# A change to a kernel

A Trainium2 kernel in raw Bass. Each change is traced through the code before it is run; then its result is given, and at the end why.

## The kernel

This version passes the check below. Parts that the changes do not touch are left out, as marked.

~~~python
from contextlib import ExitStack
import concourse.bass as bass
from concourse import mybir
F32 = mybir.dt.float32
F32R = mybir.dt.float32r
I32 = mybir.dt.int32
ALU = mybir.AluOpType
ACT = mybir.ActivationFunctionType
AX = mybir.AxisListType
P = 128
QB = 16
EXP_LN = "natural_log_exp_and_others"
# ... lines 13 to 27 left out
    def plus(self, d):
        return Step(self.q + (self.p + d) // 4, (self.p + d) % 4) if (self.p + d) // 4 else Step(self.q, self.p + d)
    def exists(self, count):
        return not isinstance(self.q, int) or 0 <= 4 * self.q + self.p < count
    def named(self):
        return not isinstance(self.q, int) or self.q >= 0
    def at(self, per, off):
        return self.q * (4 * per) + (self.p * per + off)
    def of_parity(self):
        return self.q * 2 + (self.p // 2 + 1)
class Quant:
    def __init__(self, sems, small, t, m):
        self.scaled, self.normed, self.rounded, self.quantised = sems
# ... lines 41 to 98 left out
    def scale_back(self, pool, out, width, n):
        _, scale, _, t, _ = self.buffers(n, width)
# ... lines 101 to 107 stand in the diff
    CL, NS, NR = ssm_d.shape[2], (ssm_d.shape[1] - 1) // 2, ssm_d.shape[1]
    NT = CL // P
    CUT = 6 * P
    WIDE = max(H, CUT)
    def sb(name, shape, dt=F32):
        return ctx.enter_context(nc.sbuf_tensor(name, shape, dt))
    def psum(name, shape):
        return ctx.enter_context(nc.psum_tensor(name, shape, F32))
    def sem(name):
        return ctx.enter_context(nc.semaphore(name))
# ... lines 118 to 124 left out
    x0 = sb("w_x0", [P, KH, CL])
    w_ip = [sb(f"w_ip{p}", [P, KH, P]) for p in range(2)]
    xb = [sb(f"w_xb{p}", [P, KC - 1 + CL]) for p in range(2)]
    xc = [sb(f"w_xc{p}", [P, CL]) for p in range(4)]
    w_x, bias, halo = sb("w_wx", [P, ND, NR]), sb("w_bias", [P, ND]), sb("w_halo", [P, ND, KC - 1])
# ... lines 130 to 132 left out
    turned = [psum(f"w_turned{p}", [P, 4, P]) for p in range(4)]
    ip, cv, ssm = [psum(f"w_ip_bank{p}", [P, CL]) for p in range(2)], psum("w_cv_bank", [P, CL]), psum("w_ssm_bank", [P, CL])
# ... lines 135 to 138 left out
    normed, quantised = q_sems[1], q_sems[3]
    w_turned, w_hi, w_lo = sem("w_turned"), sem("w_hi"), sem("w_lo")
    taps_loaded, diag_set, diag_stored = sem("taps_loaded"), sem("diag_set"), [sem(f"diag_stored{p}") for p in range(4)]
    xt_loaded, ln_vec, half_set, rstd_ready = sem("w_xt_loaded"), sem("w_ln_vec"), sem("w_half_set"), sem("w_rstd_ready")
    x0_turned, x0_copied = sem("w_x0_turned"), sem("w_x0_copied")
    ip_loaded, ip_done, ip_copied = [sem(f"w_ip_loaded{p}") for p in range(2)], sem("w_ip_done"), sem("w_ip_copied")
    cv_done, cv_copied, xc_ready = sem("w_cv_done"), sem("w_cv_copied"), sem("w_xc_ready")
    xc_stored = [sem(f"w_xc_stored{p}") for p in range(4)]
    small_loaded, ssm_done, ssm_copied, ends_stored = (
        sem(f"w_{n}") for n in ("small_loaded", "ssm_done", "ssm_copied", "ends_stored"))
# ... lines 149 to 160 left out
    UNITS = {"turn": 1, "ip": KH, "cv": KC, "ssm": 1}
# ... lines 162 to 186 left out
    def _(sp):
        def store_diag(i):
            sp.wait_ge(diag_set, KC * (i + 1))
            sp.dma_start(tap_d[i], diag[i % 4][:, :, :]).then_inc(diag_stored[i % 4], 16)
        def load_ip(i):
            if i >= 2:
                sp.wait_ge(ip_done, i - 1)
            sp.dma_start(w_ip[i % 2][:, :, :],
                         W_in.rearrange("(k p) n -> p k n", p=P)[:, :, i * P:(i + 1) * P]).then_inc(ip_loaded[i % 2], 16)
        def store_xc(i):
# ... lines 197 to 202 stand in the diff
            for to, a, b in ((NS, 0, NS), (0, NS, 2 * NS), (2 * NS, 2 * NS, NR)):
                sp.dma_start(ssm_d[0, to:to + b - a, :], ssm_sb[a:b, :]).then_inc(ends_stored, 16)
# ... lines 205 to 229 left out
        for i in range(ND):
            if groups[made_at["cv", i]][0] + 7 >= len(steps):
                store_xc(i)
        store_ends()
# ... lines 234 to 240 stand in the diff
        for s in range(len(steps) + 1):
            if s < len(steps):
                width = steps[s][1]
                if s >= 2:
                    pool.wait_ge(quantised, s - 1)
# ... lines 246 to 257 left out
        _, _, dest, col, off = steps[s]
# ... lines 259 to 342 left out
        for task in ended[len(groups) - 1]:
            copy_out(*task)
    @block.tensor
    def _(pe):
# ... lines 347 to 378 left out
        for g, (s, b, nb) in enumerate(groups):
            pe.wait_ge(quantised, s + 1)
            if g >= 4:
                pe.wait_ge(w_lo, g - 3)
            for k in range(nb):
                last = nc.tensor.transpose(turned[g % 4][:, k, :], wq[s % 2][:, (b + k) * P:(b + k + 1) * P],
                                           ident[:, :])
# ... lines 386 to 397 stand in the diff
    def sb(name, shape, dt=F32):
        return ctx.enter_context(nc.sbuf_tensor(name, shape, dt))
    def psum(name, shape):
        return ctx.enter_context(nc.psum_tensor(name, shape, F32))
    def sem(name):
        return ctx.enter_context(nc.semaphore(name))
    xt = [sb(f"xt{p}", [P, H]) for p in range(2)]
    xn, xq = sb("xn", [P, H]), sb("xq", [P, H])
# ... lines 406 to 412 stand in the diff
    h_small, h_m = sb("h_small", [P, 3, I // QB]), sb("h_m", [P, I])
    hqt = [sb(f"hqt{s}", [P, NI, P], F32R) for s in range(2)]
    rt = [sb(f"rt{p}", [P, H]) for p in range(2)]
    gate = [psum(f"gate{p}", [P, 512]) for p in range(2)]
    up = [psum(f"up{p}", [P, 512]) for p in range(2)]
    turn = [psum(f"turn{p}", [P, 4, P]) for p in range(2)]
    down = [psum(f"down{p}", [P, 512]) for p in range(2)]
    half_set = sem("half_set")
# ... lines 421 to 428 stand in the diff
    res_stored, rt_loaded = ([sem(f"{s}{p}") for p in range(2)] for s in ("res_stored", "rt_loaded"))
    q_x = Quant(qx_sems, [q_small], [xq], [q_m])
# ... lines 431 to 438 left out
        for i in range(TILES - 4, TILES + lag):
            part(Step.number(i))
# ... lines 441 to 448 stand in the diff
    @block.sync
    def _(sp):
        def part(t):
            ahead, turned, done, due = t.plus(2), t.plus(1), t.plus(-3), t.plus(-1)
            if ahead.exists(TILES):
                if t.exists(TILES):
                    sp.wait_ge(ln_vec, t.at(4, 4))
                sp.dma_start(xt[ahead.p % 2][:, :], rows(x, ahead)).then_inc(x_loaded[ahead.p % 2], 16)
            if done.exists(TILES):
                sp.wait_ge(res_ready, done.at(1, 1))
                sp.dma_start(rows(res, done), rt[done.p % 2][:, :]).then_inc(res_stored[done.p % 2], 16)
            if due.exists(TILES):
                if due.plus(-2).exists(TILES):
# ... lines 462 to 474 stand in the diff
    def _(dve):
        nc.vector.memset(half[:, :], -0.5).then_inc(half_set, 1)
        def norm(t):
            dve.wait_ge(x_loaded[t.p % 2], t.of_parity() * 16)
            nc.vector.bn_stats(stats[:, :], xt[t.p % 2][:, :]).then_inc(ln_vec, 1)
            dve.wait_ge(ln_vec, t.at(4, 1))
            nc.vector.memset(scrap[:, :], 0.0)
            nc.vector.bn_aggr(mv[:, :], stats[:, :]).then_inc(ln_vec, 1)
# ... lines 483 to 489 stand in the diff
                                    ALU.subtract, ALU.mult).then_inc(ln_vec, 1)
            dve.wait_ge(ln_vec, t.at(4, 4))
            q_x.scales(nc.vector, xn[:, :], H, t)
        def multiply(t, j):
            a, b = JS[j]
            bank = gu_bank(t, j)
# ... lines 496 to 500 left out
        def low_h(t, g):
            a, b = TG[g]
            dve.wait_ge(hq_hi, t.plus(-2).at(NT, g + 1))
            nc.vector.tensor_tensor(hqt[1][:, a:b, :], turn[turn_bank(t, g)][:, 0:b - a, :],
                                    hqt[0][:, a:b, :].bitcast(F32), ALU.subtract).then_inc(hq_lo, 1)
        def low_x(t):
# ... lines 507 to 513 stand in the diff
            has_h = t.plus(-2).exists(TILES)
            if done.exists(TILES):
                dve.wait_ge(rt_loaded[done.p % 2], done.of_parity() * 16)
                dve.wait_ge(down_done, done.at(1, 1))
# ... lines 518 to 543 left out
    def _(pool):
        pool.wait_ge(half_set, 1)
        def part(t):
            after, before = t.plus(1), t.plus(-1)
            if before.exists(TILES):
                q_h.normalise(nc.gpsimd, h[before.p][:, :], I, before)
            if after.exists(TILES):
# ... lines 551 to 557 stand in the diff
                q_h.scale_back(nc.gpsimd, h[before.p][:, :], I, before)
        over_tiles(pool, part, 1, 1)
    @block.scalar
    def _(act):
        def silu(t, j):
            a, b = JS[j]
            bank = gu_bank(t, j)
# ... lines 565 to 575 left out
        def part(t):
            after = t.plus(1)
# ... lines 578 to 583 left out
            if t.exists(TILES):
# ... lines 585 to 601 stand in the diff
    def _(pe):
# ... lines 603 to 608 left out
        def turn_blocks(bank, src, a, b):
            for k in range(a, b):
                last = nc.tensor.transpose(bank[:, k - a, :], src[:, k * P:(k + 1) * P], ident[:, :])
            return last
# ... lines 613 to 624 left out
        def turn_h(t, g):
            two = t.plus(-2)
            if g == 0:
# ... lines 628 to 646 stand in the diff
                gate_up(t, 0)
            if two.exists(TILES):
                turn_h(t, 0)
                turn_h(t, 1)
            if t.exists(TILES):
# ... lines 652 to 663 stand in the diff
                pe.wait_ge(hq_lo, two.at(NT, NT))
                split_product(down[two.p % 2][:, :], [
# ... lines 666 to 668 left out
class Chunk:
# ... lines 670 to 677 left out
    def plus(self, d):
        return Chunk(self.q, self.r + d)
    def exists(self, count):
        return not isinstance(self.q, int) or 0 <= self.c < count
    def at(self, per, off):
# ... lines 683 to 689 stand in the diff
    ND, GD, NT, KC = DI // P, 4, CL // P, conv_w.shape[2]
    NR = 2 * NS + 1
    GW = GD * P
    SLOTS = 2 * NS
    LAG = 5
    LT = NT - 1
    WEIGHED = (0, 1, 2, 3, 4, 6, 7, 8, 10, 11, 12, 13, 14, 15, 16, 17, 18, 19, 20, 21, 22, 23, 24, 25, 26, 28, 30, 31)
    LATE = 2
    assert ND == 2 * GD and NT == 4 and D == CL and GW == 512 and KC == 4
    def sb(name, shape, dt=F32):
        return ctx.enter_context(nc.sbuf_tensor(name, shape, dt))
    def psum(name, shape):
        return ctx.enter_context(nc.psum_tensor(name, shape, F32))
    def sem(name):
        return ctx.enter_context(nc.semaphore(name))
    w_in, w_out = sb("w_in", [P, KH, 2 * DI]), sb("w_out", [P, GD, D])
# ... lines 706 to 708 left out
    a_neg = sb("a_neg", [P, ND, NS])
# ... lines 710 to 715 stand in the diff
    dt = [sb(f"dt{g}", [P, GD, CL]) for g in range(2)]
    u = [sb(f"u{g}", [P, GD, CL]) for g in range(2)]
# ... lines 718 to 728 left out
    yt = [sb(f"yt{p}", [P, GD, P]) for p in range(2)]
# ... lines 730 to 732 left out
    ht = [psum(f"ht{p}", [P, GD, P]) for p in range(2)]
    mm = [psum(f"mm{p}", [P, 512]) for p in range(2)]
# ... lines 735 to 741 stand in the diff
    ct_done, ct_copied = sem("ct_done"), sem("ct_copied")
# ... lines 743 to 749 left out
    b_loaded, c_loaded = ([sem(f"{s}_loaded{p}") for p in range(4)] for s in "bc")
# ... lines 751 to 766 stand in the diff
        for unit in range(UNITS[part_[1]]):
            while room == 0 or place < part_[0]:
                place += 1
                room = (4 * (place + 1)) // 3 - (4 * place) // 3
# ... lines 771 to 777 stand in the diff
              21: [("ln", 1, 0), ("ln", 1, 1)], 23: [("add", 1, 0)], 26: [("ip", 3)], 29: [("cv", 2)],
              31: [("silu_xc", 0), ("silu_xc", 1)], 33: [("add", 1, 1)], 34: [("yt", 1, 2)], 37: [("cv", 3)],
# ... lines 780 to 784 left out
              87: [("z", 0, 3), ("silu_z", 0, 0), ("silu_z", 0, 1)], 92: [("ssm",), ("yt", 0, 0)],
              93: [("yt", 0, 1)], 97: [("abs", 0, 0), ("add", 0, 0)], 98: [("ct",), ("abs", 0, 1)],
# ... lines 787 to 803 stand in the diff
    add_no = {m: i for i, m in enumerate((k, t) for k in range(SLOTS) for t in range(NT)
# ... lines 805 to 808 left out
        return c.at(ADDS, max(i for (a, b), i in add_no.items() if b == t and a <= k) + 1)
# ... lines 810 to 814 left out
        return c.at(128, n - 2) if n >= 3 else c.at(128, (126, 127, 125)[n] + 1 - 128)
# ... lines 816 to 821 stand in the diff
            return c if g == 1 else c.plus(1)
        if what in ("wo", "yt", "y2", "silu_z", "add", "load", "store"):
            return c.plus(-1) if g == 1 else c
        return c
    def is_first(o):
        return isinstance(o.q, int) and o.c == 0
    def wait(eng, sem_, value):
        if not isinstance(value, int) or value > 0:
            eng.wait_ge(sem_, value)
# ... lines 831 to 838 left out
    def copied_out(c, task):
        what, args = task[1], task[2:]
        o = whose(c, what, args[0] if args else None)
        if what == "ip":
# ... lines 843 to 848 stand in the diff
    def token_rows(dram, c, t):
        start = c.at(CL, t * P)
        return dram[start:start + P, :] if isinstance(start, int) else dram[bass.ds(start, P), :]
    block = ctx.enter_context(nc.Block())
    @block.sync
    def _(sp):
        w_in_rows = W_in.rearrange("(k p) n -> p k n", p=P)
        def chunk_of(dram, c):
            return dram[c.c] if isinstance(c.q, int) else dram[bass.ds(c.c, 1)].rearrange("o p k t -> (o p) k t")
        def ssm_rows(c, a, b):
            return (ssm_d[c.c, a:b, :] if isinstance(c.q, int) else
                    ssm_d[bass.ds(c.c, 1), a:b, :].rearrange("o r t -> (o r) t"))
# ... lines 861 to 866 stand in the diff
            if k % 4 == 0 or k < 3:
                wait(sp, ssm_stored, c.at(16, 16))
            row = NS + k % NS
            sp.dma_start(b_rep[k % 4][:, :], ssm_rows(c, row, row + 1).broadcast_to([P, CL])).then_inc(b_loaded[k % 4], 16)
        def load_c(c, k):
            w, row = weigh_no[k], k % NS
# ... lines 873 to 875 left out
        def move(c, what, *args):
# ... lines 877 to 882 left out
            elif what == "w_out":
                g, = args
                o = c.plus(-g)
# ... lines 886 to 900 stand in the diff
                    wait(sp, u_ready, o.at(8, 0))
                    wait(sp, ssm_copied, o.at(1, 1))
# ... lines 903 to 913 left out
        def part(c):
            for k in range(SLOTS):
# ... lines 916 to 919 left out
                if k + 3 < SLOTS:
                    if c.exists(NC):
                        load_b(c, k + 3)
# ... lines 923 to 929 stand in the diff
        sp.dma_start(dt_rep[:, :], ssm_rows(c0, 2 * NS, NR).broadcast_to([P, CL])).then_inc(dt_rep_loaded, 16)
        sp.dma_start(dtb[:, :], dt_bias.rearrange("(k p) -> p k", p=P), allow_slow_non_contiguous=True).then_inc(dtb_loaded, 16)
# ... lines 932 to 934 left out
        for i in range(0, GD, 2):
            sp.dma_start(xc[:, i:i + 2, :], xc_d[:, i:i + 2, :]).then_inc(xc0_loaded[i // 2], 16)
        sp.dma_start(ssm_sb[:, :], ssm_rows(c0, 0, NR)).then_inc(ssm0_loaded, 16)
        for dest, src in ((dpar[:, :], D_param.rearrange("(k p) -> p k", p=P)),
                          (w_x_raw[:, :, :], W_x.rearrange("(k p) n -> p k n", p=P)),
                          (tap_bias[:, :], conv_b.rearrange("(k p) -> p k", p=P))):
# ... lines 941 to 947 stand in the diff
            load_taps(c1, i)
        sp.dma_start(xc[:, GD:ND, :], xc_d[:, GD:ND, :]).then_inc(xc0_loaded[2], 16)
        sp.dma_start(x_z[:, :, :], chunk_of(xnt, c0)).then_inc(x_z_loaded, 16)
        sp.dma_start(w_in[:, :, DI:2 * DI], w_in_rows[:, :, DI:2 * DI]).then_inc(w_in_z_loaded, 16)
        over_chunks(sp, part, 0)
        for p in range(2):
            sp.wait_ge(rt_stored[p], 64 * NC)
    @block.gpsimd
    def _(pool):
# ... lines 957 to 975 left out
        def extra(c, what, g, half):
            o = whose(c, what, g)
            if not o.exists(NC) or (what in ("sp", "du") and g == 0 and is_first(o)):
                return
            j = 2 * half
            two = slice(j, j + 2)
            if what == "y2":
                wait(pool, z_ready, o.at(4, 2 * g + half + 1))
                wait(pool, summed, sums(o, NS * g + NS - 1, j + 1))
                if half == LT // 2:
                    wait(pool, yw_added, o.at(2, g + 1))
                nc.gpsimd.tensor_tensor(sz[:, two, :], acc[g][:, two, :], sz[:, two, :], ALU.mult).then_inc(y2_ready, 2)
            elif what == "sp":
                wait(pool, sp_ops, o.at(16, 8 * g + 7 + half))
                wait(pool, relu_set, o.at(8, 4 * g + j + 2))
                nc.gpsimd.tensor_tensor(dt[g][:, two, :], dt[g][:, two, :], u[g][:, two, :], ALU.add).then_inc(dt_ready, 2)
            else:
                wait(pool, xc_ready, o.at(ND, GD * g + j + 2))
                if is_first(o):
                    pool.wait_ge(xc0_loaded[2], 16)
                wait(pool, dt_ready, o.at(8, 4 * g + j + 2))
                nc.gpsimd.tensor_tensor(u[g][:, two, :], dt[g][:, two, :], xc[:, GD * g + j:GD * g + j + 2, :],
                                        ALU.mult).then_inc(u_ready, 2)
        def part(c):
            for k in range(SLOTS):
                if c.exists(NC):
                    drive(c, k)
                done, m = (c, k - 2) if k >= 2 else (c.plus(-1), k + SLOTS - 2)
# ... lines 1004 to 1009 left out
    def _(act):
# ... lines 1011 to 1017 stand in the diff
                i = args[0]
                x, made = xb[i % 2], mm[bank_of("ip", i)]
                wait(act, cv_done, o.at(ND, i - 1))
                wait(act, ip_done, o.at(ND, i + 1))
                if o.second:
                    wait(act, halo_kept, o.in_firsts(ND, i + 1))
# ... lines 1024 to 1030 left out
            if what == "cv":
                i = args[0]
                if i % GD == 0:
# ... lines 1034 to 1036 left out
                    wait(act, ssm_done, o.at(1, 0))
                wait(act, cv_done, o.at(ND, i + 1))
                nc.scalar.activation(xc[:, i, :], mm[bank_of("cv", i)][:, :], ACT.Copy).then_inc(cv_copied, 1)
                return
            if what == "silu_xc":
# ... lines 1042 to 1047 stand in the diff
                    wait(act, ssm_stored, o.at(16, 0))
                    wait(act, ssm_done, o.at(1, 1))
                    nc.scalar.activation(ssm_sb[:, :], mm[bank_of("ssm")][0:NR, :], ACT.Copy).then_inc(ssm_copied, 1)
# ... lines 1051 to 1092 left out
            else:
                two = dt[g][:, 2 * t:2 * t + 2, :]
                if what == "exp":
                    wait(act, sp_ops, 4 * t + 2 if g == 0 and is_first(o) else o.at(16, 8 * g + 2 * t + 2))
                    nc.scalar.activation(two, two, ACT.Exp, scale=-1.0).then_inc(sp_ops, 1)
                else:
                    wait(act, sp_ops, 4 * t + 3 if g == 0 and is_first(o) else o.at(16, 8 * g + 5 + t))
                    nc.scalar.activation(two, two, ACT.Ln, bias=1.0).then_inc(sp_ops, 1)
        def keep_states(c, k):
# ... lines 1102 to 1108 stand in the diff
                nc.scalar.activation(d_diag[:, i, :], ident[:, :], ACT.Copy, scale=dpar[:, i:i + 1]).then_inc(d_set, 1)
        def first_steps():
            before = Chunk(0, -1)
# ... lines 1112 to 1117 left out
        def first_sums(n):
            before = Chunk(0, -1)
            if n == 0:
                act.wait_ge(small_loaded, 48)
# ... lines 1122 to 1130 stand in the diff
        def part(c):
            for n in range(4 * SLOTS):
                if c.exists(NC):
# ... lines 1134 to 1137 left out
                    nc.scalar.activation(decay[n % 3][:, :], dt[g][:, j, :], ACT.Exp,
                                         scale=a_neg[:, GD * g + j, s:s + 1]).then_inc(decay_ready, 1)
                if n % 4 == 3:
                    kept, k = (c, n // 4 - 1) if n >= 4 else (c.plus(-1), SLOTS - 1)
                    if kept.exists(NC) and not kept.second:
                        keep_states(kept, k)
                if isinstance(c.q, int) and c.c == 0:
                    first_sums(n)
                for what in ACT_AT.get(n, ()):
                    extra(c, *what)
                if any(what[0].startswith("silu") for what in ACT_AT.get(n, ())):
                    nc.scalar.preload_act_table_set(EXP_LN)
        over_chunks(act, part, 0)
    @block.vector
    def _(dve):
        dve.wait_ge(a_exp, 1)
        nc.vector.tensor_scalar(a_neg[:, :, :], a_neg[:, :, :], -1.0, None, ALU.mult).then_inc(w_set, 1)
        for half in range(2):
            two = slice(2 * half, 2 * half + 2)
# ... lines 1157 to 1199 left out
        def part(c):
            for n in range(4 * SLOTS):
                before, m = (c, n - LAG) if n >= LAG else (c.plus(-1), n + 4 * SLOTS - LAG)
# ... lines 1203 to 1206 left out
                for g in range(2):
                    owner = c if g == 0 else c.plus(-1)
                    if n == (64 * (g + 1) + LAG + 4) % 128 and owner.exists(NC):
                        add_weighed(owner, g)
# ... lines 1211 to 1222 stand in the diff
                for back in range(n - 2, -len(MM) - 1, -2):
                    owner, sem_, value = copied_out(c if back >= 0 else c.plus(-1), MM[back % len(MM)])
                    if owner.exists(NC):
                        wait(pe, sem_, value)
                        break
            bank, first, last = mm[n % 2], unit == 0, unit == UNITS[what] - 1
            if what == "ip":
                i, k = args[0], unit
# ... lines 1231 to 1237 stand in the diff
                i, k = args[0], unit
                if first:
                    wait(pe, tap_loaded[i % 2], o.at(64, 16 * (i // 2) + 16))
                    wait(pe, ip_copied, o.at(ND, i + 1))
                tap = KC - 1 - k
                skip = 0 if o.second else k
                made, done = nc.tensor.matmul(bank[:, skip:], tap_diag[i % 2][:, tap, :], xb[i % 2][:, tap + skip:tap + CL],
                                              start=first, stop=last), cv_done
            elif what == "z":
                (g, t), k = args, unit
                if first:
                    if isinstance(c.q, int) and c.c == 0 and (g, t) == (0, 0):
                        pe.wait_ge(w_in_z_loaded, 16)
                    wait(pe, x_z_loaded, o.at(16, 16))
# ... lines 1252 to 1257 stand in the diff
                wait(pe, xc_ready, o.at(ND, unit + 1))
                made, done = nc.tensor.matmul(bank[0:NR, :], w_x[:, unit, :], xc[:, unit, :],
                                              start=first, stop=last), ssm_done
            elif what == "ct":
                wait(pe, ssm_copied, o.at(1, 1))
                if is_first(o):
                    pe.wait_ge(ssm0_loaded, 16)
                for t in range(NT):
                    made, done = nc.tensor.matmul(bank[:, t * NS:(t + 1) * NS], ssm_sb[0:NS, t * P:(t + 1) * P],
# ... lines 1267 to 1324 left out
def program(nc, x, W_in, conv_w, conv_b, W_x, A_log, D_param, dt_bias, W_out, w_gate, w_up, w_down, out):
    T, H = x.shape
    I = w_gate.shape[0]
    CL = 512
# ... lines 1329 to 1334 stand in the diff
    with ExitStack() as whole:
        ident = whole.enter_context(nc.sbuf_tensor("ident", [P, P], F32))
        with ExitStack() as ffn:
# ... lines 1338 to 1348 stand in the diff
    import numpy as np
    import concourse.bacc as bacc
    from concourse.bass_utils import run_bass_kernel_spmd
    nc = bacc.Bacc("TRN2", target_bir_lowering=False, num_devices=1)
    arrays, args = {}, []
    for name in _INS:
        a = np.ascontiguousarray(inputs[name])
        arrays[f"in_{name}"] = a
        args.append(nc.dram_tensor(f"in_{name}", a.shape, mybir.dt.from_np(a.dtype), kind="ExternalInput").ap())
    shape = inputs['L0_attn_x'].shape
    out = nc.dram_tensor("out_0", shape, F32, kind="ExternalOutput").ap()
    args[0] = args[0].rearrange("b l d -> (b l) d")
# ... lines 1361 to 1363 left out
~~~

## The check

Each version is built for the chip and then run in the instruction-level simulator with its race detector on. The run must end, and the outputs must be finite and agree with the reference within bounds. A version can fail by a data race, a semaphore race, a deadlock, NaN or inf, wrong values, a read of memory that it has not written, or a refusal by the build. The simulator fills memory that was never written with NaN and refuses most reads of bytes that still belong to an earlier tile.

## Change 1, to the kernel above

~~~diff
--- before.py
+++ after.py
@@ -101,7 +101,7 @@
         pool.wait_ge(self.rounded, n.at(4, 4))
         pool.tensor_tensor(out.rearrange("p (b k) -> p b k", k=QB), t.rearrange("p (b k) -> p b k", k=QB),
                            scale.unsqueeze(2).broadcast_to([P, width // QB, QB]), ALU.mult).then_inc(self.quantised, 1)
-def phase_w(nc, ctx, w_gate, w_up, w_down, conv_w, gu, wd, ident, tap_d, x, W_in, conv_b, W_x, xc_d, halo_d, ssm_d):
+def phase_w(nc, ctx, w_gate, w_up, w_down, conv_w, gu, wd, ident, tap_d, x, W_in, conv_b, W_x, xc_d, halo_d, ssm_d, xnt):
     H, I = w_gate.shape[1], w_gate.shape[0]
     NI, NH, KH = I // P, H // P, H // P
     ND, KC = tap_d.shape[0], tap_d.shape[2]
@@ -197,6 +197,8 @@
             sp.wait_ge(xc_ready, i + 1)
             sp.dma_start(xc_d[:, i, :], xc[i % 4][:, :]).then_inc(xc_stored[i % 4], 16)
         def store_ends():
+            sp.wait_ge(x0_copied, NT)
+            sp.dma_start(xnt[0], x0[:, :, :]).then_inc(ends_stored, 16)
             sp.wait_ge(ip_copied, ND)
             sp.dma_start(halo_d, halo[:, :, :]).then_inc(ends_stored, 16)
             sp.wait_ge(ssm_copied, 1)
@@ -234,7 +236,7 @@
         for p in range(4):
             sp.wait_ge(diag_stored[p], 16 * (ND // 4))
             sp.wait_ge(xc_stored[p], 16 * (ND // 4))
-        sp.wait_ge(ends_stored, 64)
+        sp.wait_ge(ends_stored, 80)
     @block.gpsimd
     def _(pool):
         ident_build(nc.gpsimd, ident, zeroed, ident_ready)
@@ -386,12 +388,11 @@
             last.then_inc(w_turned, 1)
             for unit in early.get(g, ()):
                 early_unit(*unit)
-def phase_a(nc, ctx, x, gu, wd, ident, res, xnt):
+def phase_a(nc, ctx, x, gu, wd, ident, res, xn_d):
     T, H = x.shape
     I = gu[0].shape[2] // 2
     KH, NI = H // P, I // P
     TILES = T // P
-    CH = xnt.shape[3] // P
     JS = [(a, min(a + 512, I)) for a in range(0, I, 512)]
     TG = [(a, min(a + 4, NI)) for a in range(0, NI, 4)]
     NJ, NT = len(JS), len(TG)
@@ -406,7 +407,6 @@
     stats, mv, rstd = sb("stats", [P, 6]), sb("mv", [P, 2]), sb("rstd", [P, 2])
     half, scrap = sb("half", [P, 1]), sb("scrap", [P, 1])
     q_small, q_m = sb("q_small", [P, 3, H // QB]), sb("q_m", [P, H])
-    xntb = sb("xntb", [P, KH, P])
     xqt = [[sb(f"xqt{p}{s}", [P, KH, P], F32R) for s in range(2)] for p in range(2)]
     sg = [sb(f"sg{p}", [P, 512]) for p in range(2)]
     h = [sb(f"h{p}", [P, I]) for p in range(4)]
@@ -421,8 +421,8 @@
     x_loaded = [sem(f"x_loaded{p}") for p in range(2)]
     ln_vec, rstd_ready = sem("ln_vec"), sem("rstd_ready")
     qx_sems, qh_sems = ([sem(f"{q}_{n}") for n in ("scaled", "normed", "rounded", "quantised")] for q in ("qx", "qh"))
-    x_turned, xnt_copied, xq_hi, xq_lo = sem("x_turned"), sem("xnt_copied"), sem("xq_hi"), sem("xq_lo")
-    xnt_stored = sem("xnt_stored")
+    x_turned, xq_hi, xq_lo = sem("x_turned"), sem("xq_hi"), sem("xq_lo")
+    xn_stored = sem("xn_stored")
     gu_done, sg_ready, h_ready = sem("gu_done"), sem("sg_ready"), sem("h_ready")
     h_turned, hq_hi, hq_lo = sem("h_turned"), sem("hq_hi"), sem("hq_lo")
     down_done, res_ready = sem("down_done"), sem("res_ready")
@@ -441,8 +441,8 @@
     def gu_bank(t, j):
         return (t.p * NJ + j) % 2
     def turn_bank(t, k):
-        return (t.p * (NT + 2) + k) % 2
-    assert (NT + 2) % 2 and NT == 3
+        return (t.p * (NT + 1) + k) % 2
+    assert NT == 3
     def rows(dram, t):
         start = t.at(P, 0)
         return dram[start:start + P, :] if isinstance(start, int) else dram[bass.ds(start, P), :]
@@ -462,13 +462,10 @@
                     sp.wait_ge(res_stored[due.p % 2], due.plus(-2).of_parity() * 16)
                 sp.dma_start(rt[due.p % 2][:, :], rows(x, due)).then_inc(rt_loaded[due.p % 2], 16)
             if turned.exists(TILES):
-                sp.wait_ge(xnt_copied, turned.at(1, 1))
-                c = turned.p * P
-                dest = (xnt[turned.q, :, :, c:c + P] if isinstance(turned.q, int) else
-                        xnt[bass.ds(turned.q, 1), :, :, c:c + P].rearrange("o p k t -> (o p) k t"))
-                sp.dma_start(dest, xntb[:, :, :]).then_inc(xnt_stored, 16)
+                sp.wait_ge(ln_vec, turned.at(4, 4))
+                sp.dma_start(rows(xn_d, turned), xn[:, :]).then_inc(xn_stored, 16)
         over_tiles(sp, part, 2, 3)
-        sp.wait_ge(xnt_stored, 16 * TILES)
+        sp.wait_ge(xn_stored, 16 * TILES)
         for p in range(2):
             sp.wait_ge(res_stored[p], 16 * (TILES // 2))
     @block.vector
@@ -483,7 +480,7 @@
             dve.wait_ge(ln_vec, t.at(4, 2))
             nc.vector.tensor_scalar(rstd[:, 0:1], mv[:, 1:2], EPS, None, ALU.add).then_inc(ln_vec, 1)
             if t.plus(-1).exists(TILES):
-                dve.wait_ge(x_turned, t.plus(-1).at(2, 1))
+                dve.wait_ge(xn_stored, t.plus(-1).at(16, 16))
                 dve.wait_ge(q_x.normed, t.plus(-1).at(1, 1))
             dve.wait_ge(rstd_ready, t.at(1, 1))
             nc.vector.tensor_scalar(xn[:, :], xt[t.p % 2][:, :], mv[:, 0:1], rstd[:, 1:2],
@@ -507,7 +504,7 @@
             after = t.plus(1)
             dve.wait_ge(xq_hi, after.at(1, 1))
             hi, lo = xqt[after.p % 2]
-            nc.vector.tensor_tensor(lo[:, :, :], turn[turn_bank(t, NT + 1)][:, :, :],
+            nc.vector.tensor_tensor(lo[:, :, :], turn[turn_bank(t, NT)][:, :, :],
                                     hi[:, :, :].bitcast(F32), ALU.subtract).then_inc(xq_lo, 1)
         def part(t):
             after, before, done = t.plus(1), t.plus(-1), t.plus(-3)
@@ -551,7 +548,7 @@
                 pool.wait_ge(ln_vec, after.at(4, 3))
                 nc.gpsimd.tensor_tensor(rstd[:, 1:2], rstd[:, 0:1], half[:, :], ALU.pow).then_inc(rstd_ready, 1)
                 if t.exists(TILES):
-                    pool.wait_ge(x_turned, t.at(2, 2))
+                    pool.wait_ge(x_turned, t.at(1, 1))
                 q_x.normalise(nc.gpsimd, xn[:, :], H, after)
                 q_x.scale_back(nc.gpsimd, xq[:, :], H, after)
             if before.exists(TILES):
@@ -585,17 +582,11 @@
                 silu(t, 1)
             if has_h:
                 high_h(t, 2)
-            if after.exists(TILES):
-                if t.exists(TILES):
-                    act.wait_ge(xnt_stored, t.at(16, 16))
-                act.wait_ge(x_turned, after.at(2, 1))
-                nc.scalar.activation(xntb[:, :, :], turn[turn_bank(t, NT)][:, :, :],
-                                     ACT.Copy).then_inc(xnt_copied, 1)
             if t.exists(TILES):
                 silu(t, 2)
             if after.exists(TILES):
-                act.wait_ge(x_turned, after.at(2, 2))
-                nc.scalar.activation(xqt[after.p % 2][0][:, :, :], turn[turn_bank(t, NT + 1)][:, :, :],
+                act.wait_ge(x_turned, after.at(1, 1))
+                nc.scalar.activation(xqt[after.p % 2][0][:, :, :], turn[turn_bank(t, NT)][:, :, :],
                                      ACT.Copy).then_inc(xq_hi, 1)
         over_tiles(act, part, 1, 2)
     @block.tensor
@@ -628,19 +619,19 @@
                 pe.wait_ge(q_h.quantised, two.at(1, 1))
             if g == 2:
                 pe.wait_ge(hq_lo, two.at(NT, 1))
+            elif g == 1 and t.exists(TILES):
+                pe.wait_ge(xq_lo, t.at(1, 1))
+            elif two.plus(-1).exists(TILES):
+                pe.wait_ge(hq_lo, two.plus(-1).at(NT, 3 - g))
+            turn_blocks(turn[turn_bank(t, g)], h[two.p], *TG[g]).then_inc(h_turned, 1)
+        def turn_x(t):
+            after, two = t.plus(1), t.plus(-2)
+            pe.wait_ge(q_x.quantised, after.at(1, 1))
+            if two.exists(TILES):
+                pe.wait_ge(hq_lo, two.at(NT, 2))
             elif t.exists(TILES):
-                pe.wait_ge((xnt_copied, xq_lo)[g], t.at(1, 1))
-            else:
-                pe.wait_ge(hq_lo, two.at(NT, g - 1))
-            turn_blocks(turn[turn_bank(t, g)], h[two.p], *TG[g]).then_inc(h_turned, 1)
-        def turn_x(t, k):
-            after, two = t.plus(1), t.plus(-2)
-            pe.wait_ge(*((ln_vec, after.at(4, 4)), (q_x.quantised, after.at(1, 1)))[k])
-            if two.exists(TILES):
-                pe.wait_ge(hq_lo, two.at(NT, 2 + k))
-            elif t.exists(TILES):
-                pe.wait_ge((xq_lo, xnt_copied)[k], t.at(1, 1))
-            turn_blocks(turn[turn_bank(t, NT + k)], (xn, xq)[k], 0, KH).then_inc(x_turned, 1)
+                pe.wait_ge(xq_lo, t.at(1, 1))
+            turn_blocks(turn[turn_bank(t, NT)], xq, 0, KH).then_inc(x_turned, 1)
         def part(t):
             after, two = t.plus(1), t.plus(-2)
             if t.exists(TILES):
@@ -652,12 +643,10 @@
                 gate_up(t, 1)
             if two.exists(TILES):
                 turn_h(t, 2)
-            if after.exists(TILES):
-                turn_x(t, 0)
             if t.exists(TILES):
                 gate_up(t, 2)
             if after.exists(TILES):
-                turn_x(t, 1)
+                turn_x(t)
             if two.exists(TILES):
                 if two.plus(-2).exists(TILES):
                     pe.wait_ge(res_ready, two.plus(-2).at(1, 1))
@@ -683,7 +672,7 @@
         return self.q * (2 * per) + (self.r * per + off)
     def in_firsts(self, per, off):
         return self.q * per + (self.r // 2 * per + off)
-def phase_b(nc, ctx, xnt, res, ssm_d, tap_d, xc_d, halo_d, ident, out, W_in, conv_w, conv_b, W_x, A_log, D_param, dt_bias, W_out):
+def phase_b(nc, ctx, xn_d, xnt, res, ssm_d, tap_d, xc_d, halo_d, ident, out, W_in, conv_w, conv_b, W_x, A_log, D_param, dt_bias, W_out):
     NC, KH, CL = xnt.shape[0], xnt.shape[2], xnt.shape[3]
     DI, NS = A_log.shape
     D = W_out.shape[1]
@@ -710,6 +699,7 @@
     tap_diag = [sb(f"tap_diag{p}", [P, KC, P]) for p in range(2)]
     xb = [sb(f"xb{p}", [P, KC - 1 + CL]) for p in range(2)]
     d_diag = sb("d_diag", [P, ND, P])
+    x_row = [sb(f"x_row{p}", [P, D]) for p in range(2)]
     x_in, x_z = sb("x_in", [P, KH, CL]), sb("x_z", [P, KH, CL])
     xc = sb("xc", [P, ND, CL])
     halo = sb("halo", [P, ND, KC - 1])
@@ -735,7 +725,8 @@
     small_loaded, w_in_x_loaded, w_in_z_loaded, w_out_loaded = (
         sem(s) for s in ("small_loaded", "w_in_x_loaded", "w_in_z_loaded", "w_out_loaded"))
     a_exp, w_set = sem("a_exp"), sem("w_set")
-    x_in_loaded, x_z_loaded = sem("x_in_loaded"), sem("x_z_loaded")
+    row_loaded, tr_done, x_copied = [sem(f"row_loaded{p}") for p in range(2)], sem("tr_done"), sem("x_copied")
+    x_stored, x_z_loaded = sem("x_stored"), sem("x_z_loaded")
     ip_done, ip_copied, cv_done, cv_copied = sem("ip_done"), sem("ip_copied"), sem("cv_done"), sem("cv_copied")
     halo_kept, xc_ready, tap_loaded = sem("halo_kept"), sem("xc_ready"), [sem(f"tap_loaded{p}") for p in range(2)]
     ssm_done, ssm_copied, ssm_stored, dt_rep_loaded = (sem(s) for s in ("ssm_done", "ssm_copied", "ssm_stored", "dt_rep_loaded"))
@@ -751,16 +742,16 @@
     weighed, w_turned, yw_added = sem("weighed"), sem("w_turned"), sem("yw_added")
     v_ready, decay_ready, scanned, turned, summed, carried = (
         sem(s) for s in ("v_ready", "decay_ready", "scanned", "turned", "summed", "carried"))
-    MM = [(0, "ip", 0), (4, "ip", 1), (7, "cv", 0), (10, "yt", 1, 0), (11, "ip", 2), (14, "cv", 1), (17, "yt", 1, 1),
+    MM = [(2, "ip", 0), (5, "ip", 1), (7, "cv", 0), (10, "yt", 1, 0), (11, "ip", 2), (14, "cv", 1), (17, "yt", 1, 1),
           (17, "wo", 1, 0), (21, "ip", 3), (24, "cv", 2), (27, "wo", 1, 1), (30, "yt", 1, 2), (31, "cv", 3),
           (34, "xd", 1, 0), (35, "ip", 4), (38, "yt", 1, 3), (39, "wo", 1, 2), (42, "xd", 1, 1), (43, "ip", 5),
           (47, "wo", 1, 3), (50, "xd", 1, 2), (51, "xd", 1, 3), (52, "cv", 4), (54, "ip", 6), (58, "cv", 5),
           (60, "ip", 7), (64, "cv", 6), (66, "z", 0, 0), (70, "cv", 7), (72, "z", 0, 1), (76, "z", 0, 2),
           (79, "z", 0, 3), (83, "ssm"), (89, "yt", 0, 0), (90, "yt", 0, 1), (91, "wo", 0, 0), (95, "ct"),
           (95, "wo", 0, 1), (99, "yt", 0, 2), (100, "xd", 0, 0), (101, "wo", 0, 2), (104, "yt", 0, 3),
-          (105, "xd", 0, 1), (106, "wo", 0, 3), (109, "xd", 0, 2), (111, "z", 1, 0), (114, "z", 1, 1),
-          (118, "xd", 0, 3), (119, "z", 1, 2), (122, "z", 1, 3)]
-    UNITS = {"ip": KH, "cv": KC, "z": KH, "wo": GD + 1, "ssm": ND, "xd": 1, "yt": 1, "ct": 1}
+          (105, "xd", 0, 1), (106, "wo", 0, 3), (109, "xd", 0, 2), (110, "tr", 0), (111, "z", 1, 0),
+          (114, "z", 1, 1), (118, "xd", 0, 3), (118, "tr", 1), (119, "z", 1, 2), (122, "z", 1, 3), (126, "tr", 2), (126, "tr", 3)]
+    UNITS = {"ip": KH, "cv": KC, "z": KH, "wo": GD + 1, "ssm": ND, "xd": 1, "yt": 1, "ct": 1, "tr": 1}
     units_at = [[] for _ in range(4 * SLOTS)]
     place, room = 0, 1
     for i, part_ in enumerate(MM):
@@ -771,7 +762,7 @@
             units_at[place].append((i, unit))
             room -= 1
     assert len(MM) % 2 == 0 and room >= 0
-    ACT_AT = {4: [("silu_z", 1, 0), ("silu_z", 1, 1)], 6: [("ip", 0), ("abs", 1, 0)], 7: [("abs", 1, 1)],
+    ACT_AT = {1: [("tr", 2)], 2: [("tr", 3)], 4: [("silu_z", 1, 0), ("silu_z", 1, 1)], 6: [("ip", 0), ("abs", 1, 0)], 7: [("abs", 1, 1)],
               8: [("abs", 1, 2)], 9: [("ip", 1), ("abs", 1, 3)], 10: [("exp", 1, 0)],
               12: [("cv", 0), ("relu", 1, 0)], 13: [("yt", 1, 0), ("relu", 1, 1), ("exp", 1, 1)],
               16: [("ip", 2), ("relu", 1, 2), ("relu", 1, 3)], 19: [("cv", 1)], 20: [("yt", 1, 1)],
@@ -787,17 +778,17 @@
               99: [("abs", 0, 2)], 100: [("abs", 0, 3)], 101: [("add", 0, 1)], 102: [("yt", 0, 2), ("exp", 0, 0)],
               103: [("xd", 0, 0), ("exp", 0, 1)], 107: [("yt", 0, 3), ("relu", 0, 0), ("add", 0, 2)],
               108: [("xd", 0, 1)], 109: [("ln", 0, 0), ("ln", 0, 1)], 111: [("relu", 0, 1)], 112: [("add", 0, 3)],
-              113: [("xd", 0, 2), ("relu", 0, 2)], 114: [("relu", 0, 3)], 116: [("z", 1, 0)], 120: [("z", 1, 1)],
-              121: [("xd", 0, 3)], 124: [("z", 1, 2)], 127: [("z", 1, 3)]}
+              113: [("xd", 0, 2), ("relu", 0, 2)], 114: [("relu", 0, 3), ("tr", 0)], 116: [("z", 1, 0)], 120: [("z", 1, 1)],
+              121: [("xd", 0, 3), ("tr", 1)], 124: [("z", 1, 2)], 127: [("z", 1, 3)]}
     POOL_AT = {3: [("y2", 1, 0)], 4: [("y2", 1, 1)], 7: [("sp", 1, 0), ("du", 1, 0)],
                11: [("sp", 1, 1), ("du", 1, 1)], 22: [("y2", 0, 0)], 23: [("y2", 0, 1)],
                29: [("sp", 0, 0), ("du", 0, 0)], 31: [("sp", 0, 1), ("du", 0, 1)]}
-    SP_AT = {2: [("w_out", 1), ("load", 1, 0), ("load", 1, 1)], 5: [("tap", 2)], 7: [("tap", 3)], 8: [("store", 1, 0)],
+    SP_AT = {1: [("x_store",)], 2: [("w_out", 1), ("load", 1, 0), ("load", 1, 1)], 5: [("tap", 2)], 7: [("tap", 3)], 8: [("store", 1, 0)],
              9: [("store", 1, 1), ("load", 1, 2)], 10: [("tap", 4), ("load", 1, 3)], 11: [("tap", 5)], 13: [("store", 1, 2)],
-             15: [("store", 1, 3), ("w_out", 0)], 16: [("tap", 6)], 17: [("tap", 7), ("x_in",)], 19: [("tap", 0)],
+             15: [("store", 1, 3), ("w_out", 0)], 16: [("tap", 6)], 17: [("tap", 7), ("row", 0), ("row", 1)], 19: [("tap", 0)],
              20: [("load", 0, 0), ("load", 0, 1)], 21: [("tap", 1)], 23: [("ssm",)], 25: [("store", 0, 0)],
-             26: [("store", 0, 1), ("load", 0, 2)], 27: [("load", 0, 3)], 28: [("store", 0, 2)], 29: [("store", 0, 3)],
-             31: [("x_z",)]}
+             26: [("store", 0, 1), ("load", 0, 2)], 27: [("load", 0, 3)], 28: [("store", 0, 2)], 29: [("store", 0, 3), ("row", 2)],
+             31: [("x_z",), ("row", 3)]}
     NW = len(WEIGHED)
     weigh_no = {k: i for i, k in enumerate(WEIGHED)}
     weighed_until = [sum(k < NS * g for k in WEIGHED) for g in range(3)]
@@ -816,6 +807,8 @@
     def bank_of(*task):
         return next(n for n, m in enumerate(MM) if m[1:] == task) % 2
     def whose(c, what, g=None):
+        if what == "tr":
+            return c.plus(2)
         if what in ("ip", "cv", "ssm", "ct", "silu_xc"):
             return c.plus(1)
         if what in ("abs", "exp", "ln", "relu", "sp", "du", "xd"):
@@ -843,6 +836,8 @@
             return o, ip_copied, o.at(ND, args[0] + 1)
         if what == "cv":
             return o, cv_copied, o.at(ND, args[0] + 1)
+        if what == "tr":
+            return o, x_copied, o.at(NT, args[0] + 1)
         if what in ("ssm", "ct"):
             return o, (ssm_copied if what == "ssm" else ct_copied), o.at(1, 1)
         return o, {"yt": yt_copied, "wo": added, "xd": acc_set, "z": z_copied}[what], o.at(8, 4 * args[0] + args[1] + 1)
@@ -861,6 +856,10 @@
         def load_taps(o, i):
             wait(sp, cv_done, o.at(ND, i - 1))
             sp.dma_start(tap_diag[i % 2][:, :, :], tap_d[i]).then_inc(tap_loaded[i % 2], 16)
+        def load_row(o, t):
+            if o.exists(NC):
+                wait(sp, tr_done, o.at(NT, t - 1))
+                sp.dma_start(x_row[t % 2][:, :], token_rows(xn_d, o, t)).then_inc(row_loaded[t % 2], 16)
         w_out_rows = W_out.rearrange("(k p) n -> p k n", p=P)
         def load_b(c, k):
             wait(sp, v_ready, c.at(128, 4 * (k - 4) + 4))
@@ -886,15 +885,19 @@
                 if o.exists(NC):
                     wait(sp, wo_done, o.at(8, 4 * g))
                     sp.dma_start(w_out[:, :, :], w_out_rows[:, GD * g:GD * g + GD, :]).then_inc(w_out_loaded, 16)
-            elif what == "x_in":
-                o = c.plus(2)
+            elif what == "row":
+                t, = args
+                load_row(c.plus(2), t)
+            elif what == "x_store":
+                o = c.plus(1)
                 if o.exists(NC):
-                    wait(sp, ip_done, o.at(ND, 0))
-                    sp.dma_start(x_in[:, :, :], chunk_of(xnt, o)).then_inc(x_in_loaded, 16)
+                    wait(sp, x_copied, o.at(NT, NT))
+                    sp.dma_start(chunk_of(xnt, o), x_in[:, :, :]).then_inc(x_stored, 16)
             elif what == "x_z":
                 o = c.plus(1)
                 if o.exists(NC):
                     wait(sp, z_done, o.at(8, 0))
+                    wait(sp, x_stored, o.at(16, 16))
                     sp.dma_start(x_z[:, :, :], chunk_of(xnt, o)).then_inc(x_z_loaded, 16)
             elif what == "ssm":
                 if o.exists(NC):
@@ -923,7 +926,9 @@
                 elif c.plus(1).exists(NC):
                     load_b(c.plus(1), k + 3 - SLOTS)
         c0, c1 = Chunk(0, 0), Chunk(0, 1)
-        sp.sem_inc(x_in_loaded, 16)
+        sp.sem_inc(x_stored, 16)
+        for p in range(2):
+            sp.sem_inc(row_loaded[p], 32)
         for p in range(2):
             sp.sem_inc(tap_loaded[p], 64)
         sp.sem_inc(ssm_stored, 16)
@@ -941,7 +946,8 @@
             sp.dma_start(dest, src, allow_slow_non_contiguous=True).then_inc(small_loaded, 16)
         for k in range(1, 3):
             load_b(c0, k)
-        sp.dma_start(x_in[:, :, :], chunk_of(xnt, c1)).then_inc(x_in_loaded, 16)
+        for t in range(NT):
+            load_row(c1, t)
         sp.dma_start(w_in[:, :, 0:DI], w_in_rows[:, :, 0:DI]).then_inc(w_in_x_loaded, 16)
         sp.dma_start(halo[:, :, :], halo_d).then_inc(halo0_loaded, 16)
         for i in range(2):
@@ -1011,7 +1017,7 @@
         nc.scalar.preload_act_table_set(EXP_LN)
         act.wait_ge(dtb_loaded, 16)
         def extra(c, what, *args):
-            o = whose(c, what, *(args[:1] if what not in ("ip", "cv", "silu_xc") else ()))
+            o = whose(c, what, *(args[:1] if what not in ("ip", "cv", "silu_xc", "tr") else ()))
             if not o.exists(NC) or (what in ("ip", "cv", "silu_xc", "ssm") and is_first(o)):
                 return
             if what == "ip":
@@ -1042,6 +1048,14 @@
                 i = args[0]
                 wait(act, cv_copied, o.at(ND, i + 1))
                 nc.scalar.activation(xc[:, i, :], xc[:, i, :], ACT.Silu, bias=tap_bias[:, i:i + 1]).then_inc(xc_ready, 1)
+                return
+            if what == "tr":
+                t = args[0]
+                wait(act, ip_done, o.at(ND, 0))
+                wait(act, x_stored, o.at(16, 0))
+                wait(act, tr_done, o.at(NT, t + 1))
+                nc.scalar.activation(x_in[:, :, t * P:(t + 1) * P], mm[bank_of("tr", t)][:, :].rearrange("p (k t) -> p k t", k=KH),
+                                     ACT.Copy).then_inc(x_copied, 1)
                 return
             if what in ("ssm", "ct"):
                 if what == "ssm":
@@ -1102,7 +1116,8 @@
             g, s = k // NS, k % NS
             wait(act, scanned, c.at(128, 4 * k + 4))
             nc.scalar.activation(carry[:, s, GD * g:GD * g + GD], h[k % 2][:, :, CL - 1], ACT.Copy).then_inc(carried, 1)
-        for sem_, count in ((ip_copied, ND), (cv_copied, ND), (halo_kept, ND), (xc_ready, ND), (ssm_copied, 1)):
+        for sem_, count in ((ip_copied, ND), (cv_copied, ND), (halo_kept, ND), (xc_ready, ND), (ssm_copied, 1),
+                            (x_copied, NT)):
             act.sem_inc(sem_, count)
         def set_d(g):
             for i in range(GD * g, GD * g + GD):
@@ -1122,9 +1137,13 @@
                 set_d(0)
             elif n == 1:
                 extra(before, "ct")
-            elif n < 6:
+            elif n < 5:
                 extra(before, "xd", 0, n - 2)
-            elif n == 8:
+            elif n < 7:
+                extra(before, *(("tr", 0), ("xd", 0, 3))[n - 5])
+            elif n < 10:
+                extra(before, "tr", n - 6)
+            elif n == 10:
                 set_d(1)
         first_steps()
         act.wait_ge(w_set, 1)
@@ -1211,12 +1230,12 @@
         over_chunks(dve, part)
     @block.tensor
     def _(pe):
-        for sem_, count in ((ip_done, ND), (cv_done, ND), (ssm_done, 1)):
+        for sem_, count in ((ip_done, ND), (cv_done, ND), (ssm_done, 1), (tr_done, NT)):
             pe.sem_inc(sem_, count)
         def products(c, n, unit):
             task = MM[n]
             what, args = task[1], task[2:]
-            o = whose(c, what, *(args[:1] if what not in ("ip", "cv") else ()))
+            o = whose(c, what, *(args[:1] if what not in ("ip", "cv", "tr") else ()))
             if not o.exists(NC) or (what in ("ip", "cv", "ssm") and is_first(o)):
                 return
             if unit == 0:
@@ -1231,7 +1250,7 @@
                 if first:
                     if isinstance(o.q, int) and (o.c, i) == (1, 0):
                         pe.wait_ge(w_in_x_loaded, 16)
-                    wait(pe, x_in_loaded, o.at(16, 16))
+                    wait(pe, x_copied, o.at(NT, NT))
                 made, done = nc.tensor.matmul(bank[:, :], w_in[:, k, i * P:(i + 1) * P], x_in[:, k, :],
                                               start=first, stop=last), ip_done
             elif what == "cv":
@@ -1252,6 +1271,12 @@
                 made, done = nc.tensor.matmul(bank[:, :], x_z[:, k, t * P:(t + 1) * P],
                                               w_in[:, k, DI + g * GW:DI + (g + 1) * GW],
                                               start=first, stop=last), z_done
+            elif what == "tr":
+                t, = args
+                wait(pe, row_loaded[t % 2], o.at(32, 16 * (t // 2) + 16))
+                for k in range(KH):
+                    made, done = nc.tensor.transpose(bank[:, k * P:(k + 1) * P], x_row[t % 2][:, k * P:(k + 1) * P],
+                                                     ident[:, :]), tr_done
             elif what == "ssm":
                 if first and isinstance(o.q, int) and o.c == 1:
                     pe.wait_ge(w_set, 4)
@@ -1329,6 +1354,7 @@
     res = nc.dram_tensor("res_d", [T, H], F32, kind="Internal").ap()
     xnt = nc.dram_tensor("xnt_d", [T // CL, P, H // P, CL], F32, kind="Internal").ap()
     ssm = nc.dram_tensor("ssm_d", [T // CL, 2 * A_log.shape[1] + 1, CL], F32, kind="Internal").ap()
+    xn = nc.dram_tensor("xn_d", [T, H], F32, kind="Internal").ap()
     tap = nc.dram_tensor("tap_d", [conv_w.shape[0] // P, P, conv_w.shape[2], P], F32, kind="Internal").ap()
     xc = nc.dram_tensor("xc_d", [P, conv_w.shape[0] // P, CL], F32, kind="Internal").ap()
     halo = nc.dram_tensor("halo_d", [P, conv_w.shape[0] // P, conv_w.shape[2] - 1], F32, kind="Internal").ap()
@@ -1338,11 +1364,11 @@
             gu = [ffn.enter_context(nc.sbuf_tensor(f"gu{s}", [P, H // P, 2 * I], F32R)) for s in range(2)]
             wd = [ffn.enter_context(nc.sbuf_tensor(f"wd{s}", [P, I // P, H], F32R)) for s in range(2)]
             with ExitStack() as ctx:
-                phase_w(nc, ctx, w_gate, w_up, w_down, conv_w, gu, wd, ident, tap, x, W_in, conv_b, W_x, xc, halo, ssm)
+                phase_w(nc, ctx, w_gate, w_up, w_down, conv_w, gu, wd, ident, tap, x, W_in, conv_b, W_x, xc, halo, ssm, xnt)
             with ExitStack() as ctx:
-                phase_a(nc, ctx, x, gu, wd, ident, res, xnt)
+                phase_a(nc, ctx, x, gu, wd, ident, res, xn)
         with ExitStack() as ctx:
-            phase_b(nc, ctx, xnt, res, ssm, tap, xc, halo, ident, out, W_in, conv_w, conv_b, W_x, A_log, D_param, dt_bias, W_out)
+            phase_b(nc, ctx, xn, xnt, res, ssm, tap, xc, halo, ident, out, W_in, conv_w, conv_b, W_x, A_log, D_param, dt_bias, W_out)
 _INS = ['L0_attn_x', 'L0_attn_W_in', 'L0_attn_conv_w', 'L0_attn_conv_b', 'L0_attn_W_x', 'L0_attn_A_log',
         'L0_attn_D_param', 'L0_attn_dt_bias', 'L0_attn_W_out', 'L0_ffn_w_gate', 'L0_ffn_w_up', 'L0_ffn_w_down']
 def kernel(**inputs):
~~~

### Trace

1. Hunks in order.
- `phase_w` takes `xnt`; `store_ends` adds a DMA `x0` to `xnt[0]`; the final wait becomes 80.
- `phase_a` writes row-major `xn_d`, drops `xntb` and `xnt_copied`, and changes `turn_bank` to four turns per tile.
- `phase_b` adds `x_row` (2 x 2 KiB) and the semaphores `row_loaded`, `tr_done`, `x_copied`, `x_stored`. It adds "tr" tasks in `MM` and `ACT_AT`, "row" and "x_store" in `SP_AT`, and an owner rule in `whose`.
- Seeds, the prologue (`first_sums`), PE and ACT bodies for "tr", and the new DRAM tensor `xn_d` follow.

2. Phase W. Is the final count right? The DMAs in `store_ends` are x0, halo and three ssm pieces: 5 x 16 = 80, matching the wait. `x0` is [P, KH, CL], as is `xnt[0]`. The increments of `x0_copied` lie in left-out lines, so that one wait rests on unseen code. The store itself is drained before the phase closes.

3. Phase A banks. With NT = 3, `t.p * 4 + k` mod 2 gives h0 bank 0, h1 bank 1, h2 bank 0, x bank 1. Does each overwrite wait for the reader?
- h0 in part 5 (two = 3) follows h2 of tile 2 and waits `hq_lo` at tile 2, count 3.
- h1 follows tile 5's x turn from part 4 and waits `xq_lo` for t = 5. When t is past the end it follows h1 of tile two-1, and 3 - g = 2 is the right count.
- h2 waits `hq_lo` count 1 of its own tile.
- x waits count 2 of `two`, or else `xq_lo` of t.
- In part 2, h0 has no wait, and bank 0 was never used before it.

The low subtraction waits for the high copy, so each `_lo` count covers both readers.

4. Phase A, `xn`. Readers are DVE `scales`, Pool `normalise` and the SP store. `norm(t)` waits `xn_stored` at 16t and `q_x.normed` of t-1 before rewriting. Tile t-1's store is issued in SP part t-2, after `ln_vec` at 4 for that tile, so only one such DMA is in flight and the full 16 has one meaning. SP part t loads x for t+2 and stores t+1, while `norm(t+1)` needs the load from part t-1 and the store of tile t from part t-1. No cycle appears. `xq` is protected by `x_turned` at (1,1), matching the single increment.

5. Does the schedule build of `MM` still fit? Units: ip 32, cv 32, z 32, wo 40, ssm 8, xd 8, yt 8, ct 1, tr 4 = 165. The slots give 4*128//3 = 170. Tail from place 119: z 4 + z 4 + tr 2 = 10 against 12. Tail from 118: 12 against 13. Tail from 99: 36 against 38. From 2: 165 against 168. Four entries were added, so the length stays even. The list builds without running over the 128 places.

6. Operands of "tr". The transposes write four 128-column pieces of one [P, 512] bank from fp32 SBUF, and ACT copies the bank to `x_in[:, :, t*P:(t+1)*P]` through a matching [P, 4, 128] view. This is legal, and each row tile yields the right blocks. `row_loaded[p]` is seeded with 32, two loads of 16 per chunk; chunk 1, t = 0 waits 32 + 16 = 48 and t = 2 waits 64. `load_row` for t waits `tr_done` at t-1, which frees the slot used by t-2.

7. Who owns each ACT "tr"? `whose` returns `c.plus(2)` for "tr", always. PE places tr 0 to 3 of chunk c+2 at 110, 119, 126, 127 of part c. ACT takes tr 0 and 1 at n = 114 and 121 of part c, but tr 2 and 3 stand at `1: [("tr", 2)], 2: [("tr", 3)]`. The call is `for what in ACT_AT.get(n, ()): extra(c, *what)` with the current c. Does anything lower the owner after the wrap to the next part? `extra` computes `o = whose(c, what, ...)` and goes to the waits; the "tr" branch uses that o. Nothing printed adjusts it. PE's look-back does adjust, with `c if back >= 0 else c.plus(-1)`, but ACT has no such form.

8. Run of ACT in part c = Chunk(0,0). At n = 0, `first_sums(0)`. At n = 1, `first_sums(1)` does "ct", then `extra(c0, "tr", 2)` has o = chunk 2. For NC above 2 it does not return early. Its first wait is `ip_done` at `o.at(ND, 0)` = 2*8 = 16. PE seeded `ip_done` with 8; reaching 16 needs all eight ip products of chunk 1.

9. Those products run in PE part 0 and start with `wait(pe, x_copied, o.at(NT, NT))` for chunk 1: 1*4 + 4 = 8. `x_copied` is seeded with 4. The other four come from ACT in `first_sums`: `("tr", 0)` at n = 5 and `extra(before, "tr", n - 6)` at n = 7, 8, 9, with before = Chunk(0,-1), hence chunk 1. All stand after n = 1 in the same ACT stream. ACT at n = 1 waits for PE's ip, and PE's ip waits for ACT at n = 5 to 9. The cycle is closed.

10. Can another increment break it? `ip_done` is raised only by the seed and the ip matmuls; `x_copied` only by the seed and the "tr" branch. `first_sums` is called after the decay of each n, in order. The third wait of the branch, `tr_done` at chunk 2, count 3 = 11, would also need PE near place 126 of part 0, which needs ACT's decays for much later n. So even past the first wait the placement stalls.

11. Is NC above 2? T is not printed. Chunks are addressed with runtime indices in pairs (`bass.ds(c.c, 1)`), which makes sense only with more than two. With two chunks the early return would skip this task.

12. Remaining places. `x_store` at k = 1 of part c takes chunk c+1 and waits `x_copied` at its 4, which suits tr 2 and 3 belonging to c+1 there; this agrees that the ACT owner is one chunk too far. `x_z` waits `x_stored` of its chunk, ordering the DRAM read after the write. The SBUF total of phase B cannot be formed; growth is 4 KiB.

13. Weighing: phase A and W close. The ACT/PE cycle in the first part of phase B stands on every schedule once a third chunk exists, and no race found comes before it. The forecast is a deadlock; the residual doubt lies in unseen lines and in NC.

Verdict before the run: it deadlocks (chance of passing: 8 in 100).

### Result

The version deadlocked.

~~~text
DeadlockException: Deadlock detected!
simulate(): machine quiescent with 6 timeline(s) still parked — deadlock:
  Core 0: PE waits for ACT, ACT waits for PE.
  The program has branches, so an instruction said to be still to come may never run.
  Core 0: PE is stuck at I-18756 (EventSemaphore, just before kernel.py:1301): acc_set (Sem207) is 0 and must be >= 2. ACT I-9151 (Activation, kernel.py:1088) would add 1, but comes 3 instructions after I-9146, where ACT is stuck; 47 more instructions would add to it.
  Core 0: ACT is stuck at I-9146 (EventSemaphore, just before kernel.py:1057): ip_done (Sem180) is 8 and must be >= 16. PE I-18805 (Matmult, kernel.py:1254) would add 1, but comes 40 instructions after I-18756, where PE is stuck; 39 more instructions would add to it.
  Core 0: DVE is stuck at I-12988 (TensorScalarPtr, kernel.py:1199): decay_ready (Sem232) is 2 and must be >= 3. ACT I-9149 (Activation, kernel.py:1157) would add 1, but comes 2 instructions after I-9146, where ACT is stuck; 765 more instructions would add to it.
  Core 0: PL is stuck at I-6753 (EventSemaphore, just before kernel.py:971): scanned (Sem233) is 2 and must be >= 4. DVE I-12988 (TensorScalarPtr, kernel.py:1199) would add 1, but DVE is stuck at it; 765 more instructions would add to it.
  Core 0: SP is stuck at I-4820 (DMACopy, kernel.py:862): tr_done (Sem176) is 4 and must be >= 5. PE I-18767 (Matmult, kernel.py:1278) would add 1, but comes 10 instructions after I-18756, where PE is stuck; 19 more instructions would add to it.
~~~

## Trying a fix

Steps 7 to 9 found it: ACT's `ip_done` 8 against 16 is `("tr", 2)`'s wait; PE's `acc_set` 0 against 2 follows. Repair: one chunk lower, skipped in part 0. Same slip: `("ip", 0)` at n = 6 needs `ip_done` 9, before the prologue's "tr" at 7 to 9.

~~~diff
--- before.py
+++ after.py
@@ -1140,8 +1140,10 @@
             elif n < 5:
                 extra(before, "xd", 0, n - 2)
-            elif n < 7:
-                extra(before, *(("tr", 0), ("xd", 0, 3))[n - 5])
-            elif n < 10:
-                extra(before, "tr", n - 6)
+            elif n == 5:
+                extra(before, "tr", 0)
+                extra(before, "xd", 0, 3)
+            elif n == 6:
+                for t in range(1, NT):
+                    extra(before, "tr", t)
             elif n == 10:
                 set_d(1)
@@ -1164,5 +1166,9 @@
                     first_sums(n)
                 for what in ACT_AT.get(n, ()):
-                    extra(c, *what)
+                    if what[0] == "tr" and what[1] >= 2:
+                        if not is_first(c):
+                            extra(c.plus(-1), *what)
+                    else:
+                        extra(c, *what)
                 if any(what[0].startswith("silu") for what in ACT_AT.get(n, ())):
                     nc.scalar.preload_act_table_set(EXP_LN)
~~~

In part 0 ACT copies all four "tr" of chunk 1 by n = 6, ahead of `("ip", 0)`, so `x_copied` reaches 8 and PE can start ip. Later parts finish tr 2 and 3 of chunk c+1 at n = 1 and 2, one copy each. The remaining risk is a second stall in the left-out PE prologue or loop peeling, or a hidden race; a pass is more likely than not. Chance of passing: 76 in 100.

The patched version passed the check.

The run confirms that both stalls are gone: the shifted owner and the earlier prologue copies let the check end with agreeing values; the patched version was not run on a chip. It cures the order instead of quieting the check, and the row transposes stay. The two hunks were tested together, so neither is proven alone. Given up: in part 0, ACT takes tr 1 to 3 in one block at n = 6.

## Why change 1 failed

The deciding rule comes from the code: two engines stall for good when each one's wait precedes, in its own stream, the increments that the other needs. A second rule covers the prologue: within one n, `first_sums(n)` runs before the `ACT_AT` tasks, so a copy has to stand at or before the n of the first task that depends on it.

Before the change, SP loaded `x_in` by DMA and PE waited on `x_in_loaded`; no ACT copy stood between them. A chip would hang too; the Trainium skill's page on debugging hangs lists unsatisfiable semaphore waits as a cause.

The trace in hindsight. The forecast was right. Steps 7 and 8 decided it, and they hold; "ACT has no such form" in step 7 is true of its `extra` calls only, since `kept` steps back with `c.plus(-1)`. Step 9's cycle through `x_copied` is real, but PE parked sooner, on xd copies behind the same ACT wait. Step 11 was a guess about T; the stalled wait settles it, since `extra` returns early unless chunk 2 exists. Step 2 rested on left-out lines for `x0_copied`, which the passing run supports. Step 9 listed n = 5 and 7 to 9 without setting them against `("ip", 0)` at n = 6, a second cycle, which is read from the code and not in the messages; the patched version has removed it.

To carry over. When a software-pipelined task is placed past the wrap into the next part, recompute its owner chunk there. Run the first part by hand, checking that prologue copies precede every wait in the same stream that depends on them.
